# A change to a kernel

A Trainium2 kernel in raw Bass. Each change is traced through the code before it is run; then its result is given, and at the end why.

## The inputs

From the reference program:

~~~python
kernel_name = 'mk_vit_tower_cls_d2_tok_img768_r4_f15d80'
~~~

The reference program's inputs, by name, type and shape:

~~~text
x: float32 [16, 3, 96, 96]
cls_tok: float32 [1, 1, 192]
L0_tok_W: float32 [192, 768]
L0_tok_b: float32 [192]
L0_attn_qkv_w: float32 [576, 192]
L0_attn_qkv_b: float32 [576]
L0_attn_grassman_scale: float32 []
L0_attn_conv_w: float32 [12, 24]
L0_attn_conv_b: float32 [12]
L0_attn_proj_w: float32 [192, 192]
L0_attn_proj_b: float32 [192]
L0_ffn_W1_w: float32 [192, 576]
L0_ffn_W1_b: float32 [576]
L0_ffn_W2_w: float32 [192, 192]
L0_ffn_W2_b: float32 [192]
L0_ffn_r_w: float32 [192, 8]
L0_ffn_r_b: float32 [8]
L0_ffn_fc_w: float32 [8, 192, 768]
L0_ffn_fc_b: float32 [8, 768]
L0_ffn_proj_w: float32 [8, 768, 192]
L0_ffn_proj_b: float32 [8, 192]
L0_ffn_ln1_w: float32 [192]
L0_ffn_ln1_b: float32 [192]
L0_ffn_ln2_w: float32 [192]
L0_ffn_ln2_b: float32 [192]
L1_attn_w_qkv: float32 [576, 192]
L1_attn_w_proj: float32 [192, 192]
L1_attn_b_proj: float32 [192]
L1_ffn_w_router: float32 [192, 8]
L1_ffn_wi: float32 [8, 192, 768]
L1_ffn_wo: float32 [8, 768, 192]
~~~

## The kernel

This version passes the check below. Parts that the changes do not touch are left out, as marked.

~~~python
from contextlib import ExitStack
import numpy as np
import concourse.bass as bass
from concourse import mybir
F32 = mybir.dt.float32
U32 = mybir.dt.uint32
I32 = mybir.dt.int32
ALU = mybir.AluOpType
ACT = mybir.ActivationFunctionType
AX = mybir.AxisListType.X
IMAGES, TOKENS, DIM, HEADS, HD = 16, 37, 192, 12, 16
PATCHES = 36
T = IMAGES // 2
HALF = 64
KC = 2
C = DIM // KC
HC = HEADS // KC
PAIRS = HC // 2
COLS = T * TOKENS
ALLC = 2 * COLS
PK = 6
FF = 768
FC = FF // 128
EXPERTS = 8
NCH = 10
CH = 4
NP = NCH * CH
CAP = 23
SLOTS = T * CAP
MATS = 2 * 2 * KC * T
R_QKVB = 0
R_PROJB = R_QKVB + 3 * DIM
R_W1B = R_PROJB + DIM
R_W2B = R_W1B + 2 * DIM
R_RB = R_W2B + DIM
R_BP = R_RB + EXPERTS
R_ALL = R_BP + DIM
Q_QKB = 0
Q_VB = Q_QKB + 4
# ... lines 40 to 43 left out
Q_PB = Q_LN2B + 2
Q_FCB = Q_PB + 2 * EXPERTS
Q_GS = Q_FCB + FC * EXPERTS
Q_CB = Q_GS + 1
Q_CW = Q_CB + 1
Q_TB = Q_CW + 2 * HEADS
Q_CLS = Q_TB + KC
Q_ALL = Q_CLS + KC
K_ID = 0
K_TRI = K_ID + 128
K_VALID = K_TRI + 128
K_ONE = K_VALID + 128
K_II = K_ONE + 128
K_PAIR = K_II + 64
K_NEG = K_PAIR + 32
K_HEAD = K_NEG + 32
K_E1 = K_HEAD + HC
K_DN = K_E1 + 128
K_I8 = K_DN + NCH
K_I23 = K_I8 + EXPERTS
K_EYE = K_I23 + CAP
K_HALF = K_EYE + 256
K_POW2 = K_HALF + 2
K_ALL = K_POW2 + EXPERTS
def vit_tower(nc, patches, tok_w, rows, cols, consts, qkv_w, proj_w, w1, w2, r_w, fc_w, pr_w,
              qkv2_w, proj2_w, router_w, wi, wo, scratch, out):
    ctx = ExitStack()
    with ctx:
        def sb(name, shape, dt=F32):
            return ctx.enter_context(nc.sbuf_tensor(name, shape, dt))
        def sem(name):
            return ctx.enter_context(nc.semaphore(name))
        def bc(ap, axis, n):
            v = ap.unsqueeze(axis)
            shape = list(v.shape)
            shape[axis] = n
            return v.broadcast_to(shape)
        PS = ctx.enter_context(nc.psum_tensor("PS", [128, 8, 512], F32))
        P = sb("P", [128, 2 * FC * ALLC])
        Q = sb("Q", [128, 8192])
        M = sb("M", [128, T * CH * 128])
        h = sb("h", [128, T, DIM])
        xn = sb("xn", [128, T, DIM])
        XT = sb("XT", [128, KC, T * 128])
        x1T = sb("x1T", [128, KC, ALLC])
        acc = sb("acc", [128, KC, ALLC])
        ytmp = sb("ytmp", [128, 2, COLS])
        row = sb("row", [128, R_ALL])
        col = sb("col", [128, Q_ALL])
        con = sb("con", [128, K_ALL])
        qkT = sb("qkT", [128, MATS, NP])
        qt = sb("qt", [128, MATS, NP])
        vpad = sb("vpad", [128, T, HEADS * 32])
# ... lines 97 to 106 left out
        wo_sb = sb("wo_sb", [128, 2, FC * DIM])
# ... lines 108 to 112 left out
        def sm(*shape):
            n = int(np.prod(shape))
            v = small[:, at[0]:at[0] + n]
            at[0] += n
            if len(shape) == 1:
                return v
            names = "abcd"[:len(shape)]
            return v.rearrange(f"p ({' '.join(names)}) -> p {' '.join(names)}",
                               **{x: s for x, s in zip(names, shape)})
# ... lines 122 to 145 left out
        wrec = sm(32)
# ... lines 147 to 149 left out
        gsc = sm(KC)
        gbi = sm(KC)
        xbar = sm(KC, IMAGES)
# ... lines 153 to 164 left out
        Gb = sb("Gb", [128, EXPERTS, IMAGES])
# ... lines 166 to 175 left out
        BD = P[:, 0:MATS * 32].rearrange("p (m c) -> p m c", m=MATS)
        S2 = P[:, 0:T * 8 * TOKENS].rearrange("p (t n) -> p t n", t=T)
        attnT = P[:, 2368:2368 + T * 512].rearrange("p (t n) -> p t n", t=T)
        BD2 = P[:, 0:32 * 32].rearrange("p (m c) -> p m c", m=32)
        oS = P[:, 3072:3072 + 32 * TOKENS].rearrange("p (m n) -> p m n", m=32)
        O = P[:, 4256:4256 + T * DIM].rearrange("p (t d) -> p t d", t=T)
        hT = [P[:, b * FC * ALLC:(b + 1) * FC * ALLC].rearrange("p (f n) -> p f n", f=FC) for b in range(2)]
        A = Q[:, 0:T * 2 * DIM].rearrange("p (t n) -> p t n", t=T)
        Gs = Q[:, 3072:5120].rearrange("p (m n) -> p m n", m=MATS)
        E = Q[:, 5120:6656].rearrange("p (a r c) -> p a r c", a=3, r=16)
# ... lines 186 to 195 left out
        GE = EXPERTS * CAP
# ... lines 197 to 200 left out
        BLK = M[:, 0:16 * C].rearrange("p (j c) -> p j c", j=16)
# ... lines 202 to 210 left out
        head = [con[0:C, K_HEAD + i:K_HEAD + i + 1] for i in range(HC)]
        eye = con[:, K_EYE:K_EYE + 256].rearrange("p (r c) -> p r c", r=16)
        XTi = XT[0:C, :, :].rearrange("p k (t a n) -> p k t a n", a=2, n=HALF)
        def xt_round(r):
            return r if r < 2 else r + 1
        def xt_bank(e, b):
            return 4 + b if e in (0, 2) else b % 2
        def qk_bank(t):
            return 2 + t % 6
        def emb_in(kc, nh):
            return PS[0:C, 4 + 2 * nh + kc, 0:8 * PATCHES].rearrange("p (x n) -> p x n", n=PATCHES)
        def emb_out(kc, nh):
            return XT[0:C, kc, nh * 512:(nh + 1) * 512].rearrange("p (x n) -> p x n", n=HALF)[:, :, 1:TOKENS]
        def cq(i, p=C, n=1):
            return col[0:p, i:i + n]
        def qb_out(a, hd):
            return Qblk[0:C, a, :, :, :].rearrange("p m c x -> p (m c) x")[:, :, hd * NCH:(hd + 1) * NCH]
        def qb_in(a):
            return qt[0:C, a * 32:a * 32 + 16, :].rearrange("p m (c n) -> p (m c) n", c=CH)
        s_col, s_ident, s_const, s_row, s_attw, s_ffnw, s_l1w = [
            sem(n) for n in ("s_col", "s_ident", "s_const", "s_row", "s_attw", "s_ffnw", "s_l1w")]
        s_w = [sem("s_w0"), sem("s_w1")]
        s_v = [sem("s_v0"), sem("s_v1")]
        s_patk = [sem(f"s_patk{k}") for k in range(PK)]
        s_tokw = [sem(f"s_tokw{k}") for k in range(PK)]
        dchain, achain, pchain = sem("dchain"), sem("achain"), sem("pchain")
        s_zero = sem("s_zero")
# ... lines 238 to 246 left out
        s_chan, s_chanv = sem("s_chan"), sem("s_chanv")
        s_gram, s_gramv = sem("s_gram"), sem("s_gramv")
        s_et, s_etv, s_tv = sem("s_et"), sem("s_etv"), sem("s_tv")
        s_piv, s_sq, s_blk = sem("s_piv"), sem("s_sq"), sem("s_blk")
        s_lc, s_inv = sem("s_lc"), sem("s_inv")
        s_back, s_bda, s_bdv = sem("s_back"), sem("s_bda"), sem("s_bdv")
        s_qt, s_qte = sem("s_qt"), sem("s_qte")
        s_qba, s_qbv, s_qbp = sem("s_qba"), sem("s_qbv"), sem("s_qbp")
        s_mixw, s_mixr, s_mix1 = sem("s_mixw"), sem("s_mixr"), sem("s_mix1")
        s_dots, s_s2, s_mixp, s_mixe = sem("s_dots"), sem("s_s2"), sem("s_mixp"), sem("s_mixe")
        s_sub, s_exp, s_att = sem("s_sub"), sem("s_exp"), sem("s_att")
        s_atp, s_atT = sem("s_atp"), sem("s_atT")
        s_av, s_oT = sem("s_av"), sem("s_oT")
        s_prj, s_h = sem("s_prj"), sem("s_h")
        s_w_ps, s_wsub, s_wexp, s_wT = sem("s_w_ps"), sem("s_wsub"), sem("s_wexp"), sem("s_wT")
        s_wv, s_os, s_scr, s_scr2 = sem("s_wv"), sem("s_os"), sem("s_scr"), sem("s_scr2")
        s_otp, s_ot = sem("s_otp"), sem("s_ot")
        s_zb = sem("s_zb")
        s_w2p, s_s = sem("s_w2p"), sem("s_s")
        s_gst, s_gps, s_gva, s_gsd, s_gsc = sem("s_gst"), sem("s_gps"), sem("s_gva"), sem("s_gsd"), sem("s_gsc")
        s_x1p, s_x1 = sem("s_x1p"), sem("s_x1")
        s_xbar, s_rps, s_nm, s_ge, s_gd, s_gbp, s_gb = [
            sem(n) for n in ("s_xbar", "s_rps", "s_nm", "s_ge", "s_gd", "s_gbp", "s_gb")]
        s_fcb, s_hp, s_gelu, s_ytmp, s_acc, s_edone = [
            sem(n) for n in ("s_fcb", "s_hp", "s_gelu", "s_ytmp", "s_acc", "s_edone")]
        s_used = sem("s_used")
        s_x2, s_x2p = sem("s_x2"), sem("s_x2p")
        s_q2, s_q2e, s_kv2, s_kv2e = sem("s_q2"), sem("s_q2e"), sem("s_kv2"), sem("s_kv2e")
        s_kvp, s_kvm, s_bd3, s_o2, s_o2e = sem("s_kvp"), sem("s_kvm"), sem("s_bd3"), sem("s_o2"), sem("s_o2e")
        s_lg, s_lsub, s_lexp, s_m12, s_rk = [sem(n) for n in ("s_lg", "s_lsub", "s_lexp", "s_m12", "s_rk")]
        s_disp, s_comb, s_xip, s_xin, s_ctp, s_ct = [
# ... lines 278 to 280 left out
        def is_used(bits, expert):
            return ((bits >> expert) & 1) != 0
        block = ctx.enter_context(nc.Block())
        @block.sync
        def _(sp):
            for k in range(PK):
                sp.dma_start(tokw[:, k, :], tok_w[:, k, :]).then_inc(s_tokw[k], 16)
                sp.dma_start(patT[:, k, :], patches[:, k, :]).then_inc(s_patk[k], 16)
            sp.dma_start(col[:, :], cols[:, :]).then_inc(s_col, 16)
            sp.dma_start(con[:, 0:K_TRI], consts[:, 0:K_TRI]).then_inc(s_ident, 16)
            sp.dma_start(con[:, K_TRI:K_ALL], consts[:, K_TRI:K_ALL]).then_inc(s_const, 16)
# ... lines 292 to 297 left out
            for b in range(2):
                sp.dma_start(wi_sb[0:C, b, :], fc_w[b, :, :]).then_inc(s_w[b], 16)
                sp.dma_start(wo_sb[:, b, :], pr_w[b, :, :]).then_inc(s_v[b], 16)
            sp.dma_start(qkv2w[0:C, :, :], qkv2_w[:, :, :]).then_inc(s_l1w, 16)
            sp.dma_start(proj2w[0:C, :, :], proj2_w[:, :, :]).then_inc(s_l1w, 16)
            sp.dma_start(routw[0:C, :, :], router_w[:, :, :]).then_inc(s_l1w, 16)
            for i in range(4):
                a, kc = divmod(i, 2)
                sp.wait_ge(s_os, i + 1)
                sp.dma_start(scratch[:, a, kc].rearrange("t p n -> p t n"),
                             oS[0:C, i * 8:(i + 1) * 8, :]).then_inc(s_scr, 16)
            sp.wait_ge(s_scr, 64)
            sp.wait_ge(s_zero, 6)
            back = scratch.rearrange("t a k p n -> t a (k p n)").rearrange("t a (m d) -> a m t d", d=DIM)
            for a in range(2):
                sp.dma_start(O[a * HALF:a * HALF + 36, :, :], back[a, 0:36]).then_inc(s_scr2, 16)
                sp.dma_start(O[a * HALF + 36:a * HALF + 37, :, :], back[a, 36:37]).then_inc(s_scr2, 16)
            for b in range(2):
                sp.wait_ge(s_w[b], 16)
                sp.wait_ge(s_v[b], 16)
            sp.wait_ge(s_used, 1)
            bits = sp.value_load(used_bits[0:1, 0:1], min_val=0, max_val=255)
            with sp.Fori(1, EXPERTS // 2) as it:
                for b in range(2):
                    with sp.If(is_used(bits, it * 2 + b)):
                        sp.wait_ge(s_edone, it * 2 + (b - 1))
                        sp.dma_start(wi_sb[0:C, b, :], fc_w[it * 2 + b, :, :]).then_inc(s_w[b], 16)
                        sp.dma_start(wo_sb[:, b, :], pr_w[it * 2 + b, :, :]).then_inc(s_v[b], 16)
                    with sp.Else():
                        sp.wait_ge(s_edone, it * 2 + (b - 1))
                        sp.sem_inc(s_w[b], 16)
                        sp.sem_inc(s_v[b], 16)
            with sp.Fori(0, EXPERTS // 2) as it:
                for b in range(2):
                    sp.wait_ge(s_edone, it * 2 + (EXPERTS + b - 1))
                    sp.dma_start(wi_sb[0:C, b, :], wi[it * 2 + b, :, :]).then_inc(s_w[b], 16)
                    sp.dma_start(wo_sb[:, b, :], wo[it * 2 + b, :, :]).then_inc(s_v[b], 16)
            for t in range(T):
                sp.wait_ge(s_res, t + 1)
                for a in range(2):
                    sp.dma_start(out[2 * t + a, :, :], h[a * HALF:a * HALF + TOKENS, t, :]).then_inc(s_out, 16)
            sp.wait_ge(s_out, 16 * IMAGES)
        @block.gpsimd
        def _(po):
            n = [0]
            def link(ins):
                n[0] += 1
                ins.then_inc(pchain, 1)
                po.wait_ge(pchain, n[0])
            po.memset(eps, 1e-5)
            po.memset(eps12, 1e-12).then_inc(s_zero, 1)
            for kc in range(KC):
                last = po.memset(XTi[:, kc, :, :, TOKENS:HALF], 0.0)
            last.then_inc(s_xpad, 1)
            po.memset(vpad[:, :, :], 0.0).then_inc(s_zero, 1)
            po.memset(qkT[:, :, :], 0.0).then_inc(s_zero, 1)
            po.memset(mixT[:, :, :], 0.0).then_inc(s_zero, 1)
            po.memset(BLK, 0.0).then_inc(s_zero, 1)
            po.wait_ge(s_col, 16)
            for kc in range(KC):
# ... lines 358 to 367 left out
            F = E[:, :, :, 16:32]
# ... lines 369 to 386 left out
        def _(pe):
            def transposes(r, tiles=range(T)):
                for t in tiles:
                    pe.wait_ge(s_xn, r * T + t + 1)
                    if r >= 1 and t >= 4:
                        pe.wait_ge(s_xt, 4 * xt_round(r) + t // 2 - 1)
                    for kc in range(KC):
                        last = pe.transpose(PS[0:C, xt_bank(xt_round(r), t // 2),
                                               kc * 256 + (t % 2) * 128:kc * 256 + (t % 2) * 128 + 128],
                                            xn[:, t, kc * C:(kc + 1) * C], ident)
                    if t % 2:
                        last.then_inc(s_xtp, 1)
            def projection(ready, per_half, w):
                for t in range(T):
                    if t % 4 == 0:
                        pe.wait_ge(ready, per_half * (t // 4 + 1))
                    for kc in range(KC):
                        last = pe.matmul(PS[:, t, 0:DIM], XT[0:C, kc, t * 128:(t + 1) * 128], w[0:C, kc, :],
                                         start=(kc == 0), stop=(kc == 1))
                    last.then_inc(s_prj, 1)
# ... lines 407 to 488 left out
                for p in range(PAIRS):
                    last = pe.matmul(PS[32 * p:32 * p + 32, j // 8, (j % 8) * 64:(j % 8) * 64 + 64],
                                     BLK[:, j, 32 * p:32 * p + 32], con[:, K_II:K_II + 64], start=True, stop=True)
            last.then_inc(s_back, 1)
            pe.wait_ge(s_bda, 1)
            pe.wait_ge(s_bdv, 1)
            for b in range(8):
                for i in range(8):
                    m = b * 8 + i
                    for p in range(PAIRS):
                        last = pe.matmul(PS[32 * p:32 * p + 32, b, i * NP:(i + 1) * NP],
                                         BD[32 * p:32 * p + 32, m, :], qkT[32 * p:32 * p + 32, m, :], start=True, stop=True)
                last.then_inc(s_qt, 1)
            pe.wait_ge(s_qte, 8)
            pe.wait_ge(s_qba, 1)
            pe.wait_ge(s_qbv, 1)
            pe.wait_ge(s_qbp, 2)
            for t in range(T + 1):
                if t < T:
                    if t >= 4:
                        pe.wait_ge(s_mixe, t - 3)
                    for c in range(CH):
# ... lines 511 to 607 left out
            for t in range(T):
                pe.wait_ge(s_s, t + 1)
                for kc in range(KC):
                    last = pe.transpose(PS[0:C, 4 + t // 2, kc * 256 + (t % 2) * 128:kc * 256 + (t % 2) * 128 + 128],
                                        xn[:, t, kc * C:(kc + 1) * C], ident)
            last.then_inc(s_x1p, 1)
            pe.wait_ge(s_gst, 1)
            pe.matmul(PS[:, 0, 0:2], con[:, K_VALID:K_VALID + 128], gst, start=True, stop=True).then_inc(s_gps, 1)
            pe.wait_ge(s_xbar, 1)
            for kc in range(KC):
                last = pe.matmul(PS[0:IMAGES, 1, 0:EXPERTS], xbar[0:C, kc, :], rw[0:C, kc, :],
# ... lines 619 to 626 left out
            with pe.Fori(0, EXPERTS // 2) as it:
                for b in range(2):
                    with pe.If(is_used(bits, it * 2 + b)):
                        pe.wait_ge(s_w[b], it * 16 + 16)
                        for i in range(2 * FC):
                            f, nh = divmod(i, 2)
                            if i >= 4:
                                pe.wait_ge(s_gelu, it * 24 + (b * 12 + i - 3))
                            for kc in range(KC):
                                last = pe.matmul(PS[:, i % 4, 0:COLS],
                                                 wi_sb[0:C, b, kc * FF + f * 128:kc * FF + (f + 1) * 128],
                                                 x1T[0:C, kc, nh * COLS:(nh + 1) * COLS], start=(kc == 0), stop=(kc == 1))
                            last.then_inc(s_hp, 1)
                        pe.wait_ge(s_v[b], it * 16 + 16)
                        pe.wait_ge(s_acc, it * 8 + (4 * b + 1))
                        for f in range(FC):
                            pe.wait_ge(s_gelu, it * 24 + (b * 12 + 2 * f + 2))
                            for kc in range(KC):
                                for nh in range(2):
                                    last = pe.matmul(PS[0:C, 4 + kc * 2 + nh, 0:COLS],
                                                     wo_sb[:, b, f * DIM + kc * C:f * DIM + (kc + 1) * C],
                                                     hT[b][:, f, nh * COLS:(nh + 1) * COLS],
                                                     start=(f == 0), stop=(f == FC - 1))
                        last.then_inc(s_edone, 1)
                    with pe.Else():
                        pe.drain().then_inc(s_hp, 2 * FC)
                        pe.drain().then_inc(s_edone, 1)
            pe.wait_ge(s_gst, 2)
            pe.matmul(PS[:, 0, 0:2], con[0:C, K_ONE:K_ONE + 128], gst[0:C], start=True, stop=True).then_inc(s_gps, 1)
            pe.wait_ge(s_x2, 2)
            for t in range(T):
                for kc in range(KC):
                    last = pe.matmul(PS[:, t, kc * C:(kc + 1) * C], XT[0:C, kc, t * 128:(t + 1) * 128], id96,
                                     start=True, stop=True, is_transpose=True)
                last.then_inc(s_x2p, 1)
            def k_v(tiles):
                for t in tiles:
                    pe.wait_ge(s_xt, 12 + t // 2 + 1)
                    if t >= 6:
                        pe.wait_ge(s_kv2e, t - 5)
                    else:
                        pe.wait_ge(s_h, T + t + 3)
                    for kc in range(KC):
                        last = pe.matmul(PS[:, qk_bank(t), 0:2 * DIM], XT[0:C, kc, t * 128:(t + 1) * 128],
                                         qkv2w[0:C, kc, DIM:3 * DIM], start=(kc == 0), stop=(kc == 1))
                    last.then_inc(s_kv2, 1)
# ... lines 673 to 784 left out
        def _(ac):
            n = [0]
            def link(ins):
                n[0] += 1
                ins.then_inc(achain, 1)
                ac.wait_ge(achain, n[0])
            def evac_xt(r, banks):
                for b in banks:
                    ac.wait_ge(s_xtp, r * 4 + b + 1)
                    ac.activation(XT[0:C, :, b * 256:(b + 1) * 256],
                                  PS[0:C, xt_bank(r, b), :].rearrange("p (k x) -> p k x", k=KC), ACT.Copy).then_inc(s_xt, 1)
            def sqrt_ln(r, hf):
                ac.wait_ge(s_var, 2 * r + hf + 1)
                ac.activation(sd[:, 4 * hf:4 * hf + 4], mv[:, 4 * hf:4 * hf + 4, 1], ACT.Sqrt, bias=eps).then_inc(s_sd, 1)
            preloads = [0]
            def preload(func):
                preloads[0] += 1
                ac.activation(dummies[:, preloads[0] - 1:preloads[0]], eps, func)
            ac.wait_ge(s_zero, 4)
            preload(ACT.Sqrt)
            ac.wait_ge(s_col, 16)
            for nh in range(2):
                ac.wait_ge(s_emb, 2 * nh + 1)
                ac.activation(emb_out(0, nh), emb_in(0, nh), ACT.Identity, bias=cq(Q_TB, C)).then_inc(s_ea, 1)
            for t in range(T):
                ac.wait_ge(s_emt, t + 1)
                ac.activation(h[:, t, :], PS[:, t % 4, 0:DIM], ACT.Copy).then_inc(s_hcopy, 1)
            for hf in range(2):
                sqrt_ln(0, hf)
# ... lines 814 to 821 left out
            for s in range(4):
                ac.wait_ge(s_gram, s + 1)
                ac.activation(Gs[0:C, s * 16:(s + 1) * 16, :], PS[0:C, s, :].rearrange("p (m x) -> p m x", m=16),
                              ACT.Copy).then_inc(s_gramv, 1)
            for b in range(2):
                ac.wait_ge(s_et, b + 1)
# ... lines 828 to 838 left out
            preload(ACT.Exp)
            ac.wait_ge(s_back, 1)
            src = PS[0:C, 0, :].rearrange("p (j m) -> p m j", j=8)
            for par in range(2):
                last = ac.activation(BD[0:C, :, par * 16:par * 16 + 8], src, ACT.Copy, scale=parity[par])
            last.then_inc(s_bda, 1)
            for b in range(0, 8, 2):
                ac.wait_ge(s_qt, b + 1)
                ac.activation(qt[0:C, b * 8:(b + 1) * 8, :], PS[0:C, b, 0:320].rearrange("p (m n) -> p m n", m=8),
                              ACT.Copy).then_inc(s_qte, 1)
            ac.wait_ge(s_qte, 8)
            for hd in (4, 5):
                for a in range(2):
                    last = ac.activation(qb_out(a, hd), qb_in(a), ACT.Copy, scale=head[hd])
            last.then_inc(s_qba, 1)
            def mix_evac(t):
                ac.wait_ge(s_mixp, t + 1)
                ac.activation(Mx[:, t, :, :, 0:TOKENS].rearrange("p c a n -> p (c a) n"),
                              PS[:, t % 4, 0:8 * TOKENS].rearrange("p (x n) -> p x n", n=TOKENS), ACT.Identity,
                              bias=convb).then_inc(s_mixe, 1)
            def exp_pair(u):
                ac.wait_ge(s_sub, u + 1)
                v = Mx[:, 2 * u:2 * u + 2, :, :, 0:TOKENS].rearrange("p t c a n -> p (t c a) n")
                ac.activation(v, v, ACT.Exp).then_inc(s_exp, 1)
# ... lines 863 to 872 left out
            for t in range(T + 1):
                if t < T:
                    ac.wait_ge(s_atp, t + 1)
                    ac.activation(attnT[:, t, :], PS[:, 4 + t % 2, :], ACT.Copy).then_inc(s_atT, 1)
                if t == 1:
                    preload(ACT.Sqrt)
# ... lines 879 to 892 left out
            for i in range(4):
                ac.wait_ge(s_chan, 8 + i + 1)
                ac.activation(vT[0:C, i * 8:(i + 1) * 8, :], PS[0:C, 4 + i, 0:COLS].rearrange("p (t n) -> p t n", t=T),
                              ACT.Identity, bias=cq(Q_VB + i % 2)).then_inc(s_chanv, 1)
            for a in range(2):
                ac.wait_ge(s_wsub, a + 1)
                ac.activation(Wm[0:C, a * 16:(a + 1) * 16, :], Wm[0:C, a * 16:(a + 1) * 16, :], ACT.Exp)\
                  .then_inc(s_wexp, 1)
            preload(ACT.Sqrt)
            ac.wait_ge(s_zero, 6)
            for b in range(4):
                ac.wait_ge(s_wv, b + 1)
                ac.activation(oS[0:C, b * 8:(b + 1) * 8, :], PS[0:C, 2 + b, 0:COLS].rearrange("p (t n) -> p t n", t=T),
                              ACT.Copy).then_inc(s_os, 1)
            evac_xt(2, range(4))
            ac.wait_ge(s_gva, 1)
            ac.activation(gg[:, 3:4], gg[:, 2:3], ACT.Sqrt, bias=eps12).then_inc(s_gsd, 1)
            preload(ACT.Exp)
            ac.wait_ge(s_x1p, 1)
            ac.wait_ge(s_gsc, 1)
            for b in range(4):
                for kc in range(KC):
                    last = ac.activation(
                        x1T[0:C, kc, b * 148:(b + 1) * 148].rearrange("p (x n) -> p x n", n=TOKENS),
                        PS[0:C, 4 + b, kc * 256:(kc + 1) * 256].rearrange("p (x n) -> p x n", n=HALF)[:, :, 0:TOKENS],
                        ACT.Identity, bias=gbi[0:C, kc:kc + 1], scale=gsc[0:C, kc:kc + 1])
            last.then_inc(s_x1, 1)
            ac.wait_ge(s_nm, 1)
            ac.activation(ga[0:IMAGES, :], sc16[0:IMAGES, :], ACT.Exp).then_inc(s_ge, 1)
            preload(ACT.Gelu_apprx_tanh)
            ac.wait_ge(s_gbp, 1)
            ac.activation(Gb[0:C, :, :].rearrange("p e b -> p (e b)"), PS[0:C, 2, 0:128], ACT.Copy).then_inc(s_gb, 1)
            ac.wait_ge(s_used, 1)
            bits = ac.value_load(used_bits[0:1, 0:1], min_val=0, max_val=255)
            with ac.Fori(0, EXPERTS // 2) as it:
                for b in range(2):
                    with ac.If(is_used(bits, it * 2 + b)):
                        ac.activation(fcb[:, b, :], fcball[:, it * 2 + b, :], ACT.Copy).then_inc(s_fcb, 1)
                        ac.wait_ge(s_fcb, it * 2 + (b + 1))
                        for i in range(2 * FC):
                            f, nh = divmod(i, 2)
                            ac.wait_ge(s_hp, it * 24 + (b * 12 + i + 1))
                            ac.activation(hT[b][:, f, nh * COLS:(nh + 1) * COLS], PS[:, i % 4, 0:COLS],
                                          ACT.Gelu_apprx_tanh,
                                          bias=fcb[:, b, f:f + 1]).then_inc(s_gelu, 1)
                    with ac.Else():
                        ac.drain().then_inc(s_gelu, 2 * FC)
                        ac.drain().then_inc(s_fcb, 1)
            preload(ACT.Sqrt)
            ac.wait_ge(s_gva, 2)
            ac.activation(gg[:, 3:4], gg[:, 2:3], ACT.Sqrt, bias=eps12).then_inc(s_gsd, 1)
            ac.wait_ge(s_gsc, 2)
            for kc in range(KC):
                ac.activation(XT[0:C, kc, :].rearrange("p (x n) -> p x n", n=HALF)[:, :, 0:TOKENS],
                              acc[0:C, kc, :].rearrange("p (x n) -> p x n", n=TOKENS), ACT.Identity,
                              bias=gbi[0:C, kc:kc + 1], scale=gsc[0:C, kc:kc + 1]).then_inc(s_x2, 1)
            sqrt_ln(2, 0)
            def kv_out(tiles):
                for t in tiles:
                    ac.wait_ge(s_kv2, t + 1)
                    ac.activation(A[:, t, :], PS[:, qk_bank(t), 0:2 * DIM], ACT.Copy)
                    ac.activation(Aabs[:, t, :], PS[:, qk_bank(t), 0:DIM], ACT.Abs).then_inc(s_kv2e, 1)
# ... lines 955 to 996 left out
        def _(ve):
            n = [0]
            def link(ins):
                n[0] += 1
                ins.then_inc(dchain, 1)
                ve.wait_ge(dchain, n[0])
            def scale_tiles(r, hf):
                ts = range(4 * hf, 4 * hf + 4)
                for t in ts:
                    last = ve.bn_aggr(mv[:, t, :], stats[:, t, :])
                last.then_inc(s_var, 1)
                ve.wait_ge(s_sd, 2 * r + hf + 1)
                link(ve.reciprocal(rstd[:, 4 * hf:4 * hf + 4], sd[:, 4 * hf:4 * hf + 4]))
                for t in ts:
                    ve.tensor_scalar(xn[:, t, :], h[:, t, :], mv[:, t, 0:1], rstd[:, t:t + 1], ALU.subtract,
                                     ALU.mult).then_inc(s_xn, 1)
            def normalise_embedding(hf):
                for t in range(4 * hf, 4 * hf + 4):
                    ve.wait_ge(s_hcopy, t + 1)
                    last = ve.bn_stats(stats[:, t, :], h[:, t, :])
                link(last)
                scale_tiles(0, hf)
            def residual_norm(r, done, base):
                for hf in range(2):
                    for t in range(4 * hf, 4 * hf + 4):
                        ve.wait_ge(done, base + t + 1)
                        ve.tensor_tensor(h[:, t, :], PS[:, t, 0:DIM], h[:, t, :], ALU.add).then_inc(s_h, 1)
                        if t % 4:
                            ve.wait_ge(s_h, (r - 1) * T + t)
                            ve.bn_stats(stats[:, t - 1, :], h[:, t - 1, :])
                    ve.wait_ge(s_h, (r - 1) * T + 4 * hf + 4)
                    link(ve.bn_stats(stats[:, 4 * hf + 3, :], h[:, 4 * hf + 3, :]))
                    scale_tiles(r, hf)
# ... lines 1030 to 1052 left out
            def mark(ins):
                n[0] += 1
                ins.then_inc(dchain, 1)
                return n[0]
# ... lines 1057 to 1119 left out
            link(ve.scalar_tensor_tensor(nsg, tsg, 1.0, rs3, ALU.add, ALU.mult))
            ve.wait_ge(s_zero, 5)
            ve.wait_ge(s_inv, 1)
            for par in range(2):
# ... lines 1124 to 1126 left out
            last.then_inc(s_blk, 1)
            ve.wait_ge(s_back, 1)
            src = PS[0:C, 1, :].rearrange("p (j m) -> p m j", j=8)
            for par in range(2):
                last = ve.tensor_scalar(BD[0:C, :, par * 16 + 8:par * 16 + 16], src, parity[par], None, ALU.mult)
            last.then_inc(s_bdv, 1)
            for b in range(1, 8, 2):
                ve.wait_ge(s_qt, b + 1)
                ve.tensor_copy(qt[0:C, b * 8:(b + 1) * 8, :], PS[0:C, b, 0:320].rearrange("p (m n) -> p m n", m=8))\
                  .then_inc(s_qte, 1)
            ve.wait_ge(s_qte, 8)
            for hd in range(4):
                for a in range(2):
                    last = ve.tensor_scalar(qb_out(a, hd), qb_in(a), head[hd], None, ALU.mult)
            last.then_inc(s_qbv, 1)
            for u in range(5):
                if u < 4:
                    v = Mx[:, 2 * u:2 * u + 2, :, :, 0:TOKENS].rearrange("p t c a n -> p (t c a) n")
                    m = mx[:, 2 * u:2 * u + 2, :].rearrange("p t x -> p (t x)")
                    ve.wait_ge(s_mixe, 2 * u + 2)
                    link(ve.tensor_reduce(m, v, AX, ALU.max))
                    ve.tensor_tensor(v, v, bc(m, 2, TOKENS), ALU.subtract).then_inc(s_sub, 1)
                if u >= 1:
                    b = u - 1
# ... lines 1151 to 1155 left out
                    link(ve.reciprocal(q, m))
                    ve.tensor_tensor(v, v, bc(q, 2, TOKENS), ALU.mult).then_inc(s_att, 1)
            ve.wait_ge(s_hb, 1)
            residual_norm(1, s_prj, 0)
# ... lines 1160 to 1163 left out
            for a in range(2):
# ... lines 1165 to 1168 left out
                                             bc(con[0:C, K_NEG:K_NEG + 32], 1, 16), ALU.mult, ALU.add))
                link(ve.tensor_reduce(wmax[0:C, a * 16:(a + 1) * 16], w, AX, ALU.max))
                ve.tensor_tensor(w, w, bc(wmax[0:C, a * 16:(a + 1) * 16], 2, 32), ALU.subtract).then_inc(s_wsub, 1)
            for a in range(2):
                w = Wm[0:C, a * 16:(a + 1) * 16, :]
                ve.wait_ge(s_wexp, a + 1)
                link(ve.tensor_reduce(wsum[0:C, a * 16:(a + 1) * 16], w, AX, ALU.add))
                link(ve.reciprocal(wrec[0:C, a * 16:(a + 1) * 16], wsum[0:C, a * 16:(a + 1) * 16]))
                link(ve.tensor_tensor(w, w, bc(wrec[0:C, a * 16:(a + 1) * 16], 2, 32), ALU.mult))
                ve.transpose(BD2[0:C, a * 16:(a + 1) * 16, :], w).then_inc(s_wT, 1)
            ve.wait_ge(s_zb, 1)
            for t in range(T):
                ve.wait_ge(s_w2p, t + 1)
                ve.tensor_tensor(xn[:, t, :], PS[:, t % 4, 0:DIM], xn[:, t, :], ALU.add).then_inc(s_s, 1)
                if t >= 1:
                    ve.wait_ge(s_s, t)
# ... lines 1185 to 1187 left out
            NALL = float(IMAGES * TOKENS * DIM)
            def global_norm(r, p, parts, bank, wcol, bcol):
                link(ve.bn_aggr(gmv[0:p], stats[0:p].rearrange("p t x -> p (t x)")[:, 0:parts]))
                ve.tensor_copy(gst[0:p, 0:1], gmv[0:p, 0:1])
                link(ve.tensor_tensor(gg[0:p, 0:1], gmv[0:p, 0:1], gmv[0:p, 0:1], ALU.mult))
                ve.tensor_tensor(gst[0:p, 1:2], gg[0:p, 0:1], gmv[0:p, 1:2], ALU.add).then_inc(s_gst, 1)
                ve.wait_ge(s_gps, r + 1)
                used = 2 * TOKENS if p == 128 else p
                link(ve.tensor_scalar(gg[:, 0:2], PS[:, bank, 0:2], 1.0 / used, None, ALU.mult))
                link(ve.tensor_tensor(gg[:, 2:3], gg[:, 0:1], gg[:, 0:1], ALU.mult))
                link(ve.tensor_tensor(gg[:, 2:3], gg[:, 1:2], gg[:, 2:3], ALU.subtract))
                ve.tensor_scalar(gg[:, 2:3], gg[:, 2:3], NALL / (NALL - 1.0), None, ALU.mult).then_inc(s_gva, 1)
                ve.wait_ge(s_gsd, r + 1)
                link(ve.reciprocal(gg[:, 4:5], gg[:, 3:4]))
                link(ve.tensor_scalar(gsc[0:C], cq(wcol, C, KC), gg[0:C, 4:5], None, ALU.mult))
                link(ve.tensor_scalar(gbi[0:C], gsc[0:C], gg[0:C, 0:1], None, ALU.mult))
                ve.tensor_tensor(gbi[0:C], cq(bcol, C, KC), gbi[0:C], ALU.subtract).then_inc(s_gsc, 1)
            global_norm(0, 128, T * 6, 0, Q_LN1W, Q_LN1B)
            ve.wait_ge(s_x1, 1)
            ve.tensor_reduce(xbar[0:C], x1T[0:C, :, :].rearrange("p k (b n) -> p (k b) n", n=TOKENS)
                             .rearrange("p (k b) n -> p k b n", k=KC), AX, ALU.add).then_inc(s_xbar, 1)
            ve.tensor_copy(acc[0:C, :, :], x1T[0:C, :, :])
            ve.wait_ge(s_rps, 1)
            link(ve.scalar_tensor_tensor(sc16[0:IMAGES], PS[0:IMAGES, 1, 0:EXPERTS], 1.0 / TOKENS,
                                         row[0:IMAGES, R_RB:R_RB + EXPERTS], ALU.mult, ALU.add))
            link(ve.tensor_reduce(gone[0:IMAGES, 0:1], sc16[0:IMAGES], AX, ALU.max))
            ve.tensor_scalar(sc16[0:IMAGES], sc16[0:IMAGES], gone[0:IMAGES, 0:1], None, ALU.subtract).then_inc(s_nm, 1)
            ve.wait_ge(s_ge, 1)
            link(ve.tensor_reduce(gone[0:IMAGES, 1:2], ga[0:IMAGES], AX, ALU.add))
# ... lines 1217 to 1233 left out
            ve.wait_ge(s_used, 1)
            bits = ve.value_load(used_bits[0:1, 0:1], min_val=0, max_val=255)
            ve.sem_inc(s_acc, 1)
            with ve.Fori(0, EXPERTS // 2) as it:
                for b in range(2):
                    with ve.If(is_used(bits, it * 2 + b)):
                        ve.wait_ge(s_edone, it * 2 + (b + 1))
                        for i in range(4):
                            kc, nh = divmod(i, 2)
                            y = ytmp[0:C, i % 2, :]
                            g = Gb[0:C, it * 2 + b, nh * 8:(nh + 1) * 8]
                            ve.scalar_tensor_tensor(y.rearrange("p (x n) -> p x n", n=TOKENS),
                                                    PS[0:C, 4 + i, 0:COLS].rearrange("p (x n) -> p x n", n=TOKENS),
                                                    col[0:C, it * 4 + (Q_PB + b * 2 + kc)].unsqueeze(1),
                                                    bc(g, 2, TOKENS), ALU.add, ALU.mult).then_inc(s_ytmp, 1)
                            ve.wait_ge(s_ytmp, it * 8 + (b * 4 + i + 1))
                            ve.tensor_tensor(acc[0:C, kc, nh * COLS:(nh + 1) * COLS],
                                             acc[0:C, kc, nh * COLS:(nh + 1) * COLS], y, ALU.add).then_inc(s_acc, 1)
                    with ve.Else():
                        ve.drain().then_inc(s_acc, 4)
                        ve.drain().then_inc(s_ytmp, 4)
            ve.wait_ge(s_acc, 4 * EXPERTS + 1)
            for i in range(4):
                kc, nh = divmod(i, 2)
# ... lines 1258 to 1279 left out
            link(ve.tensor_reduce(lmax, lg, AX, ALU.max))
            ve.tensor_tensor(pr[:, :, :], lg, bc(lmax, 2, EXPERTS), ALU.subtract).then_inc(s_lsub, 1)
            ve.wait_ge(s_lexp, 1)
            link(ve.tensor_reduce(lmax, pr[:, :, :], AX, ALU.add))
# ... lines 1284 to 1338 left out
    for hd in range(HEADS):
# ... lines 1340 to 1351 left out
    def chunks(w, parts, size):
        return w.reshape(parts, size, -1).transpose(1, 0, 2)
# ... lines 1354 to 1389 left out
def kernel(**inputs):
    import concourse.bacc as bacc
    from concourse.bass_utils import run_bass_kernel_spmd
    arrays = {f"in_{k}": np.ascontiguousarray(v) for k, v in layout({k: np.asarray(v) for k, v in inputs.items()}).items()}
    nc = bacc.Bacc("TRN2", target_bir_lowering=False, num_devices=1)
    args = [nc.dram_tensor(k, v.shape, mybir.dt.from_np(v.dtype), kind="ExternalInput").ap() for k, v in arrays.items()]
    scratch = nc.dram_tensor("scratch", (T, 2, KC, C, TOKENS), F32, kind="Internal").ap()
    out = nc.dram_tensor("out_0", (IMAGES, TOKENS, DIM), F32, kind="ExternalOutput").ap()
    vit_tower(nc, *args, scratch, out)
    return run_bass_kernel_spmd(nc, [arrays], core_ids=[0]).results[0]["out_0"]
~~~

## The check

Each version is built for the chip and then run in the instruction-level simulator with its race detector on. The run must end, and the outputs must be finite and agree with the reference within bounds. A version can fail by a data race, a semaphore race, a deadlock, NaN or inf, wrong values, a read of memory that it has not written, or a refusal by the build. The simulator fills memory that was never written with NaN and refuses most reads of bytes that still belong to an earlier tile.

## Change 1, to the kernel above

~~~diff
--- before.py
+++ after.py
@@ -221,12 +221,17 @@
             return PS[0:C, 4 + 2 * nh + kc, 0:8 * PATCHES].rearrange("p (x n) -> p x n", n=PATCHES)
         def emb_out(kc, nh):
             return XT[0:C, kc, nh * 512:(nh + 1) * 512].rearrange("p (x n) -> p x n", n=HALF)[:, :, 1:TOKENS]
+        def x1_in(b, kc):
+            return PS[0:C, 4 + b, kc * 256:(kc + 1) * 256].rearrange("p (x n) -> p x n", n=HALF)[:, :, 0:TOKENS]
+        def x1_out(b, kc):
+            return x1T[0:C, kc, b * 148:(b + 1) * 148].rearrange("p (x n) -> p x n", n=TOKENS)
         def cq(i, p=C, n=1):
             return col[0:p, i:i + n]
         def qb_out(a, hd):
             return Qblk[0:C, a, :, :, :].rearrange("p m c x -> p (m c) x")[:, :, hd * NCH:(hd + 1) * NCH]
         def qb_in(a):
             return qt[0:C, a * 32:a * 32 + 16, :].rearrange("p m (c n) -> p (m c) n", c=CH)
+        QK_BANKS = (0, 1, 4, 5, 2, 3, 6, 7)
         s_col, s_ident, s_const, s_row, s_attw, s_ffnw, s_l1w = [
             sem(n) for n in ("s_col", "s_ident", "s_const", "s_row", "s_attw", "s_ffnw", "s_l1w")]
         s_w = [sem("s_w0"), sem("s_w1")]
@@ -250,7 +255,8 @@
         s_piv, s_sq, s_blk = sem("s_piv"), sem("s_sq"), sem("s_blk")
         s_lc, s_inv = sem("s_lc"), sem("s_inv")
         s_back, s_bda, s_bdv = sem("s_back"), sem("s_bda"), sem("s_bdv")
-        s_qt, s_qte = sem("s_qt"), sem("s_qte")
+        s_qt = sem("s_qt")
+        s_qea, s_qed = sem("s_qea"), sem("s_qed")
         s_qba, s_qbv, s_qbp = sem("s_qba"), sem("s_qbv"), sem("s_qbp")
         s_mixw, s_mixr, s_mix1 = sem("s_mixw"), sem("s_mixr"), sem("s_mix1")
         s_dots, s_s2, s_mixp, s_mixe = sem("s_dots"), sem("s_s2"), sem("s_mixp"), sem("s_mixe")
@@ -259,7 +265,8 @@
         s_av, s_oT = sem("s_av"), sem("s_oT")
         s_prj, s_h = sem("s_prj"), sem("s_h")
         s_w_ps, s_wsub, s_wexp, s_wT = sem("s_w_ps"), sem("s_wsub"), sem("s_wexp"), sem("s_wT")
-        s_wv, s_os, s_scr, s_scr2 = sem("s_wv"), sem("s_os"), sem("s_scr"), sem("s_scr2")
+        s_wv, s_os, s_scr2 = sem("s_wv"), sem("s_os"), sem("s_scr2")
+        s_scr = [sem("s_scr0"), sem("s_scr1")]
         s_otp, s_ot = sem("s_otp"), sem("s_ot")
         s_zb = sem("s_zb")
         s_w2p, s_s = sem("s_w2p"), sem("s_s")
@@ -267,8 +274,8 @@
         s_x1p, s_x1 = sem("s_x1p"), sem("s_x1")
         s_xbar, s_rps, s_nm, s_ge, s_gd, s_gbp, s_gb = [
             sem(n) for n in ("s_xbar", "s_rps", "s_nm", "s_ge", "s_gd", "s_gbp", "s_gb")]
-        s_fcb, s_hp, s_gelu, s_ytmp, s_acc, s_edone = [
-            sem(n) for n in ("s_fcb", "s_hp", "s_gelu", "s_ytmp", "s_acc", "s_edone")]
+        s_fcb, s_hp, s_gelu, s_yp, s_ytmp, s_acc, s_edone = [
+            sem(n) for n in ("s_fcb", "s_hp", "s_gelu", "s_yp", "s_ytmp", "s_acc", "s_edone")]
         s_used = sem("s_used")
         s_x2, s_x2p = sem("s_x2"), sem("s_x2p")
         s_q2, s_q2e, s_kv2, s_kv2e = sem("s_q2"), sem("s_q2e"), sem("s_kv2"), sem("s_kv2e")
@@ -305,11 +312,11 @@
                 a, kc = divmod(i, 2)
                 sp.wait_ge(s_os, i + 1)
                 sp.dma_start(scratch[:, a, kc].rearrange("t p n -> p t n"),
-                             oS[0:C, i * 8:(i + 1) * 8, :]).then_inc(s_scr, 16)
-            sp.wait_ge(s_scr, 64)
+                             oS[0:C, i * 8:(i + 1) * 8, :]).then_inc(s_scr[a], 16)
             sp.wait_ge(s_zero, 6)
             back = scratch.rearrange("t a k p n -> t a (k p n)").rearrange("t a (m d) -> a m t d", d=DIM)
             for a in range(2):
+                sp.wait_ge(s_scr[a], 32)
                 sp.dma_start(O[a * HALF:a * HALF + 36, :, :], back[a, 0:36]).then_inc(s_scr2, 16)
                 sp.dma_start(O[a * HALF + 36:a * HALF + 37, :, :], back[a, 36:37]).then_inc(s_scr2, 16)
             for b in range(2):
@@ -492,16 +499,17 @@
             last.then_inc(s_back, 1)
             pe.wait_ge(s_bda, 1)
             pe.wait_ge(s_bdv, 1)
-            for b in range(8):
+            for b in QK_BANKS:
                 for i in range(8):
                     m = b * 8 + i
                     for p in range(PAIRS):
                         last = pe.matmul(PS[32 * p:32 * p + 32, b, i * NP:(i + 1) * NP],
                                          BD[32 * p:32 * p + 32, m, :], qkT[32 * p:32 * p + 32, m, :], start=True, stop=True)
                 last.then_inc(s_qt, 1)
-            pe.wait_ge(s_qte, 8)
-            pe.wait_ge(s_qba, 1)
-            pe.wait_ge(s_qbv, 1)
+            pe.wait_ge(s_qea, 4)
+            pe.wait_ge(s_qed, 4)
+            pe.wait_ge(s_qba, 2)
+            pe.wait_ge(s_qbv, 2)
             pe.wait_ge(s_qbp, 2)
             for t in range(T + 1):
                 if t < T:
@@ -639,17 +647,21 @@
                             last.then_inc(s_hp, 1)
                         pe.wait_ge(s_v[b], it * 16 + 16)
                         pe.wait_ge(s_acc, it * 8 + (4 * b + 1))
-                        for f in range(FC):
-                            pe.wait_ge(s_gelu, it * 24 + (b * 12 + 2 * f + 2))
-                            for kc in range(KC):
-                                for nh in range(2):
-                                    last = pe.matmul(PS[0:C, 4 + kc * 2 + nh, 0:COLS],
-                                                     wo_sb[:, b, f * DIM + kc * C:f * DIM + (kc + 1) * C],
-                                                     hT[b][:, f, nh * COLS:(nh + 1) * COLS],
-                                                     start=(f == 0), stop=(f == FC - 1))
-                        last.then_inc(s_edone, 1)
+                        for i in range(4):
+                            kc, nh = divmod(i, 2)
+                            for f in range(FC):
+                                if i == 0:
+                                    pe.wait_ge(s_gelu, it * 24 + (b * 12 + 2 * f + 2))
+                                last = pe.matmul(PS[0:C, 4 + i, 0:COLS],
+                                                 wo_sb[:, b, f * DIM + kc * C:f * DIM + (kc + 1) * C],
+                                                 hT[b][:, f, nh * COLS:(nh + 1) * COLS],
+                                                 start=(f == 0), stop=(f == FC - 1))
+                            last.then_inc(s_yp, 1)
+                        pe.wait_ge(s_yp, it * 8 + (4 * b + 4))
+                        pe.sem_inc(s_edone, 1)
                     with pe.Else():
                         pe.drain().then_inc(s_hp, 2 * FC)
+                        pe.drain().then_inc(s_yp, 4)
                         pe.drain().then_inc(s_edone, 1)
             pe.wait_ge(s_gst, 2)
             pe.matmul(PS[:, 0, 0:2], con[0:C, K_ONE:K_ONE + 128], gst[0:C], start=True, stop=True).then_inc(s_gps, 1)
@@ -842,15 +854,18 @@
             for par in range(2):
                 last = ac.activation(BD[0:C, :, par * 16:par * 16 + 8], src, ACT.Copy, scale=parity[par])
             last.then_inc(s_bda, 1)
-            for b in range(0, 8, 2):
-                ac.wait_ge(s_qt, b + 1)
-                ac.activation(qt[0:C, b * 8:(b + 1) * 8, :], PS[0:C, b, 0:320].rearrange("p (m n) -> p m n", m=8),
-                              ACT.Copy).then_inc(s_qte, 1)
-            ac.wait_ge(s_qte, 8)
-            for hd in (4, 5):
-                for a in range(2):
-                    last = ac.activation(qb_out(a, hd), qb_in(a), ACT.Copy, scale=head[hd])
-            last.then_inc(s_qba, 1)
+            for n, b in enumerate(QK_BANKS):
+                if n % 2 == 0:
+                    ac.wait_ge(s_qt, n + 1)
+                    ac.activation(qt[0:C, b * 8:(b + 1) * 8, :], PS[0:C, b, 0:320].rearrange("p (m n) -> p m n", m=8),
+                                  ACT.Copy).then_inc(s_qea, 1)
+                elif n < 4:
+                    a = n // 2
+                    ac.wait_ge(s_qea, a + 1)
+                    ac.wait_ge(s_qed, a + 1)
+                    for hd in (4, 5):
+                        last = ac.activation(qb_out(a, hd), qb_in(a), ACT.Copy, scale=head[hd])
+                    last.then_inc(s_qba, 1)
             def mix_evac(t):
                 ac.wait_ge(s_mixp, t + 1)
                 ac.activation(Mx[:, t, :, :, 0:TOKENS].rearrange("p c a n -> p (c a) n"),
@@ -899,23 +914,16 @@
                 ac.activation(Wm[0:C, a * 16:(a + 1) * 16, :], Wm[0:C, a * 16:(a + 1) * 16, :], ACT.Exp)\
                   .then_inc(s_wexp, 1)
             preload(ACT.Sqrt)
-            ac.wait_ge(s_zero, 6)
-            for b in range(4):
-                ac.wait_ge(s_wv, b + 1)
-                ac.activation(oS[0:C, b * 8:(b + 1) * 8, :], PS[0:C, 2 + b, 0:COLS].rearrange("p (t n) -> p t n", t=T),
-                              ACT.Copy).then_inc(s_os, 1)
             evac_xt(2, range(4))
             ac.wait_ge(s_gva, 1)
             ac.activation(gg[:, 3:4], gg[:, 2:3], ACT.Sqrt, bias=eps12).then_inc(s_gsd, 1)
             preload(ACT.Exp)
             ac.wait_ge(s_x1p, 1)
             ac.wait_ge(s_gsc, 1)
-            for b in range(4):
+            for b in range(2):
                 for kc in range(KC):
-                    last = ac.activation(
-                        x1T[0:C, kc, b * 148:(b + 1) * 148].rearrange("p (x n) -> p x n", n=TOKENS),
-                        PS[0:C, 4 + b, kc * 256:(kc + 1) * 256].rearrange("p (x n) -> p x n", n=HALF)[:, :, 0:TOKENS],
-                        ACT.Identity, bias=gbi[0:C, kc:kc + 1], scale=gsc[0:C, kc:kc + 1])
+                    last = ac.activation(x1_out(b, kc), x1_in(b, kc), ACT.Identity, bias=gbi[0:C, kc:kc + 1],
+                                         scale=gsc[0:C, kc:kc + 1])
             last.then_inc(s_x1, 1)
             ac.wait_ge(s_nm, 1)
             ac.activation(ga[0:IMAGES, :], sc16[0:IMAGES, :], ACT.Exp).then_inc(s_ge, 1)
@@ -1130,15 +1138,17 @@
             for par in range(2):
                 last = ve.tensor_scalar(BD[0:C, :, par * 16 + 8:par * 16 + 16], src, parity[par], None, ALU.mult)
             last.then_inc(s_bdv, 1)
-            for b in range(1, 8, 2):
-                ve.wait_ge(s_qt, b + 1)
+            for i in range(4):
+                b = QK_BANKS[2 * i + 1]
+                ve.wait_ge(s_qt, 2 * i + 2)
                 ve.tensor_copy(qt[0:C, b * 8:(b + 1) * 8, :], PS[0:C, b, 0:320].rearrange("p (m n) -> p m n", m=8))\
-                  .then_inc(s_qte, 1)
-            ve.wait_ge(s_qte, 8)
-            for hd in range(4):
-                for a in range(2):
-                    last = ve.tensor_scalar(qb_out(a, hd), qb_in(a), head[hd], None, ALU.mult)
-            last.then_inc(s_qbv, 1)
+                  .then_inc(s_qed, 1)
+                if i < 2:
+                    ve.wait_ge(s_qed, i + 1)
+                    ve.wait_ge(s_qea, i + 1)
+                    for hd in range(4):
+                        last = ve.tensor_scalar(qb_out(i, hd), qb_in(i), head[hd], None, ALU.mult)
+                    last.then_inc(s_qbv, 1)
             for u in range(5):
                 if u < 4:
                     v = Mx[:, 2 * u:2 * u + 2, :, :, 0:TOKENS].rearrange("p t c a n -> p (t c a) n")
@@ -1172,10 +1182,14 @@
             for a in range(2):
                 w = Wm[0:C, a * 16:(a + 1) * 16, :]
                 ve.wait_ge(s_wexp, a + 1)
+                ve.transpose(BD2[0:C, a * 16:(a + 1) * 16, :], w).then_inc(s_wT, 1)
                 link(ve.tensor_reduce(wsum[0:C, a * 16:(a + 1) * 16], w, AX, ALU.add))
                 link(ve.reciprocal(wrec[0:C, a * 16:(a + 1) * 16], wsum[0:C, a * 16:(a + 1) * 16]))
-                link(ve.tensor_tensor(w, w, bc(wrec[0:C, a * 16:(a + 1) * 16], 2, 32), ALU.mult))
-                ve.transpose(BD2[0:C, a * 16:(a + 1) * 16, :], w).then_inc(s_wT, 1)
+            ve.wait_ge(s_zero, 6)
+            for b in range(4):
+                ve.wait_ge(s_wv, b + 1)
+                ve.tensor_tensor(oS[0:C, b * 8:(b + 1) * 8, :], PS[0:C, 2 + b, 0:COLS].rearrange("p (t n) -> p t n", t=T),
+                                 bc(wrec[0:C, b * 8:(b + 1) * 8], 2, TOKENS), ALU.mult).then_inc(s_os, 1)
             ve.wait_ge(s_zb, 1)
             for t in range(T):
                 ve.wait_ge(s_w2p, t + 1)
@@ -1203,9 +1217,17 @@
                 link(ve.tensor_scalar(gbi[0:C], gsc[0:C], gg[0:C, 0:1], None, ALU.mult))
                 ve.tensor_tensor(gbi[0:C], cq(bcol, C, KC), gbi[0:C], ALU.subtract).then_inc(s_gsc, 1)
             global_norm(0, 128, T * 6, 0, Q_LN1W, Q_LN1B)
+            ve.wait_ge(s_gsc, 1)
+            ve.wait_ge(s_x1p, 1)
+            for b in range(2, 4):
+                for kc in range(KC):
+                    last = ve.tensor_scalar(x1_out(b, kc), x1_in(b, kc), gsc[0:C, kc:kc + 1], gbi[0:C, kc:kc + 1],
+                                            ALU.mult, ALU.add)
+            link(last)
+            x1i = x1T[0:C, :, :].rearrange("p k (b n) -> p k b n", n=TOKENS)
+            ve.tensor_reduce(xbar[0:C, :, 8:16], x1i[:, :, 8:16], AX, ALU.add)
             ve.wait_ge(s_x1, 1)
-            ve.tensor_reduce(xbar[0:C], x1T[0:C, :, :].rearrange("p k (b n) -> p (k b) n", n=TOKENS)
-                             .rearrange("p (k b) n -> p k b n", k=KC), AX, ALU.add).then_inc(s_xbar, 1)
+            ve.tensor_reduce(xbar[0:C, :, 0:8], x1i[:, :, 0:8], AX, ALU.add).then_inc(s_xbar, 1)
             ve.tensor_copy(acc[0:C, :, :], x1T[0:C, :, :])
             ve.wait_ge(s_rps, 1)
             link(ve.scalar_tensor_tensor(sc16[0:IMAGES], PS[0:IMAGES, 1, 0:EXPERTS], 1.0 / TOKENS,
@@ -1237,18 +1259,22 @@
             with ve.Fori(0, EXPERTS // 2) as it:
                 for b in range(2):
                     with ve.If(is_used(bits, it * 2 + b)):
-                        ve.wait_ge(s_edone, it * 2 + (b + 1))
-                        for i in range(4):
-                            kc, nh = divmod(i, 2)
-                            y = ytmp[0:C, i % 2, :]
-                            g = Gb[0:C, it * 2 + b, nh * 8:(nh + 1) * 8]
-                            ve.scalar_tensor_tensor(y.rearrange("p (x n) -> p x n", n=TOKENS),
-                                                    PS[0:C, 4 + i, 0:COLS].rearrange("p (x n) -> p x n", n=TOKENS),
-                                                    col[0:C, it * 4 + (Q_PB + b * 2 + kc)].unsqueeze(1),
-                                                    bc(g, 2, TOKENS), ALU.add, ALU.mult).then_inc(s_ytmp, 1)
-                            ve.wait_ge(s_ytmp, it * 8 + (b * 4 + i + 1))
-                            ve.tensor_tensor(acc[0:C, kc, nh * COLS:(nh + 1) * COLS],
-                                             acc[0:C, kc, nh * COLS:(nh + 1) * COLS], y, ALU.add).then_inc(s_acc, 1)
+                        for i in range(5):
+                            if i < 4:
+                                kc, nh = divmod(i, 2)
+                                y = ytmp[0:C, i % 2, :]
+                                g = Gb[0:C, it * 2 + b, nh * 8:(nh + 1) * 8]
+                                ve.wait_ge(s_yp, it * 8 + (b * 4 + i + 1))
+                                ve.scalar_tensor_tensor(y.rearrange("p (x n) -> p x n", n=TOKENS),
+                                                        PS[0:C, 4 + i, 0:COLS].rearrange("p (x n) -> p x n", n=TOKENS),
+                                                        col[0:C, it * 4 + (Q_PB + b * 2 + kc)].unsqueeze(1),
+                                                        bc(g, 2, TOKENS), ALU.add, ALU.mult).then_inc(s_ytmp, 1)
+                            if i >= 1:
+                                kc, nh = divmod(i - 1, 2)
+                                y = ytmp[0:C, (i - 1) % 2, :]
+                                ve.wait_ge(s_ytmp, it * 8 + (b * 4 + i))
+                                ve.tensor_tensor(acc[0:C, kc, nh * COLS:(nh + 1) * COLS],
+                                                 acc[0:C, kc, nh * COLS:(nh + 1) * COLS], y, ALU.add).then_inc(s_acc, 1)
                     with ve.Else():
                         ve.drain().then_inc(s_acc, 4)
                         ve.drain().then_inc(s_ytmp, 4)
~~~

### Trace

1. The diff, hunk by hunk.
 - Adds helpers `x1_in` (PSUM banks 4–7), `x1_out` (x1T) and `QK_BANKS`.
 - Splits `s_qte` into `s_qea` and `s_qed`, splits `s_scr` by `a`, and adds `s_yp`.
 - SP: the scratch stores count per `a`; each read-back waits 32.
 - PE: qt banks run in the order 0,1,4,5,2,3,6,7, and the waits become 4, 4, 2, 2.
 - PE experts: output loop is i outer, f inner; `s_yp` per bank; `sem_inc(s_edone)`.
 - ACT: qt evacuation and head copies interleave; the oS evacuation goes; x1 keeps banks 4 and 5.
 - DVE: the same interleave; the transpose precedes normalisation; oS is scaled by `wrec`; x1 banks 6 and 7; the xbar reduce splits; the expert accumulate is skewed by one.

2. qt counts. Does each `qb_in(a)` see finished banks? `qb_in(0)` is m 0–15, banks 0 and 1; `qb_in(1)` is m 32–47, banks 4 and 5. ACT takes n=0,2,4,6: banks 0,4,2,6 at `s_qt` 1,3,5,7. DVE takes banks 1,5,3,7 at 2,4,6,8. At n=1 ACT waits `s_qea` 1 and `s_qed` 1 (banks 0, 1); at n=3 both 2 (banks 4, 5). n=5 and n=7 fall through. DVE at i=0 and i=1 waits the same pairs. Single-writer semaphores on FIFO engines make each count name one set of copies. Totals are 4, 4, 2, 2, matching PE's waits.

3. Can ACT and DVE block each other there? DVE increments `s_qed` to i+1 before it waits for `s_qea` i+1, and ACT increments `s_qea` before it waits for `s_qed`. PE writes all eight banks without waiting on either. There is no cycle, and evacuated banks are not rewritten until PE has `s_qea` 4 and `s_qed` 4. Qblk is now written before the last qt banks are done; its declaration is left out, so an alias cannot be checked. The printed chain puts these writes after `s_back` and the BD work.

4. A Python name: ACT has `n = [0]`, and `link` reads that variable with `n[0] += 1`. The new `for n, b in enumerate(QK_BANKS):` in the same function rebinds `n` to an int, 7 at the end. A later ACT call of `link` would raise a TypeError while building. After the loop the printed ACT lines call or define `evac_xt`, `sqrt_ln`, `preload`, `mix_evac`, `exp_pair` and `kv_out`; the printed bodies among these use no `link`, and order through named semaphores. Some later ACT lines are left out, so this remains a risk but is not shown to be met.

5. Scratch. i=0,1 add 16 each to `s_scr[0]`, i=2,3 to `s_scr[1]`. A wait at 32 is the full sum of both stores, as the Trainium skill's DMA page demands: only the full increment means that the data has landed. The view `back[a]` reads only that `a` of scratch. The O write begins after all four `s_os` waits, because SP issues all stores first. O is P columns 4256–5791 and oS 3072–4255, so the outstanding store of a=1 is not overwritten.

6. Deferred normalisation. `BD2` is now the block transpose of the exponentials. With BD2 stationary, output row j sums over c of w[j, m, c]·v, so its divisor is `wsum[j, m]`: same partition, same m. oS slots b*8 to b*8+7 use `wrec` b*8 to b*8+7. The matmul lines are left out; the a/kc/t order of the oS stores agrees with this indexing. Masked blocks stay near zero after exp, so the algebra is unchanged. `w` is only read by the transpose and the reduce; both reciprocals are linked before use.

7. oS engine move. DVE waits `s_zero` 6 and `s_wv` b+1, takes one PSUM input and one SBUF broadcast, and writes fp32 SBUF. SP still sees `s_os` 1..4. DVE does this before `s_zb` and the `s_w2p` waits; `s_w2p` depends on O, which depends on `s_os`, so that order is the one needed. ACT's removed waits guarded only its oS writes; `evac_xt(2)` has `s_xtp`.

8. x1 split. ACT reads banks 4, 5 and writes x1T columns 0–295; DVE reads banks 6, 7 and writes 296–591. Bank collision is excluded by different banks. `s_x1p` follows the last transpose; DVE waits its own `s_gsc` 1 for gbi. `link(last)` settles the DVE half before the reduce of images 8–15; `s_x1` settles ACT's half before images 0–7. The second reduce carries `s_xbar`, after the first on a FIFO engine. PE reads xbar and then x1T behind `s_xbar` 1, which covers both halves.

9. Expert matmuls. For i=0, f=0..5 waits gelu 2..12 above the base, so all hT is present for i=1..3. Each bank 4+i holds one group, started at f=0, and groups are in different banks. Expert e waits `s_acc` 4e+1, thus all earlier bank reads and acc updates. `s_yp` rises by 4 in either branch: bases 0, 4, 8, …, 28. PE waits 4e+4 before `sem_inc(s_edone, 1)`, so this sequencer increment is a real completion signal; SP's weight reload remains safe.

10. DVE skew. i=0: y0 into slot 0. i=1: y1 into slot 1, wait `s_ytmp` base+1, add slot 0. i=2: y2 into slot 0. The write directly follows the add that read slot 0; is that a hazard? Both are adjacent on VectorE, which the skill calls strict FIFO. The stale data it warns of is a read after a write; here an older read precedes a newer write, and the newer write emerges from the same pipe only after the older inputs have entered it. i=4 adds slot 1 after base+4. Last expert: `s_ytmp` 32, `s_acc` 33, as the final wait expects.

11. Bank sharing in that loop: DVE reads 4+i after `s_yp` base+i+1 while PE writes 5+i or later. The first add of expert e+1 reads acc behind `s_yp`, itself behind PE's `s_acc` wait, so the old read-after-write order across experts survives. Skipped experts use drains: PE adds 4 to `s_yp`, DVE 4 to both of its counts.

12. Weighing. No printed line breaks an order or a count. The riskiest new access is the rewrite of ytmp slot 0 at i=2, closed by FIFO order on VectorE. The rebinding of `n` would be a build failure if an unseen later ACT line calls `link`; that, and an unseen alias of Qblk, are the doubts left. A pass is forecast.

Verdict before the run: it passes the check (chance of passing: 73 in 100).

### Result

The version failed with a data race.

~~~text
RaceCondition: Single-core race (core 0)
WRITE(ytmp) without proper synchronization with prior op READ(ytmp) which is DVE instruction #399, but this WRITE is only synchronized with DVE instructions through #397.
Prior Instruction I-4029 : DVE TensorTensor wait:S[s_ytmp]>=R[DVE_tmp_4000] out=[dt.float32@acc_set:[[1184, 96], [1, 296]]] in=[dt.float32@acc_set:[[1184, 96], [1, 296]], dt.float32@ytmp_set:[[592, 96], [1, 296]]] op=AluOpType.add  update:S[s_acc]++1
Current Instruction I-4033 : DVE TensorScalarPtr out=[dt.float32@ytmp_set:[[592, 96], [1, 296]]] in=[dt.float32@PS_set+3072:[[4096, 96], [1, 296]], dt.float32@col_set:R[DVE_tmp_4038][[108, 96], [1, 1]], dt.float32@Gb_set:R[DVE_tmp_4016][[128, 96], [1, 8], [0, 37]]] op0=AluOpType.add reverse0=False op1=AluOpType.mult reverse1=False apply_transpose=False is_tensor_scalar_addr=False is_scalar_tensor_tensor=True is_tensor_tensor_scan=False negate_second_output=False  update:S[s_ytmp]++1
~~~

## Trying a fix

The message says that a write of ytmp (I-4033, scalar_tensor_tensor) is not synchronized with its read by the add I-4029, DVE #399; the write's synchronization reaches only #397. Per expert DVE now issues y0, y1, a wait for `s_ytmp` base+1, add 0, then y2 into slot 0. That wait covers y0 only, so nothing orders y2 after add 0's read; step 10 accepted queue order instead. The skewed `for i in range(5):` set it off: before, the wait for y1 followed add 0 and covered it. At i=3, y3 meets add 1 in slot 1 likewise. A repair can wait for add i-2 before y i. `s_acc` counts it: one initial increment, earlier experts' four each, then i-1 adds, hence it*8 + 4b + i. This keeps the skew and two slots.

~~~diff
--- before.py
+++ after.py
@@ -1265,4 +1265,6 @@
                                 y = ytmp[0:C, i % 2, :]
                                 g = Gb[0:C, it * 2 + b, nh * 8:(nh + 1) * 8]
+                                if i >= 2:
+                                    ve.wait_ge(s_acc, it * 8 + (b * 4 + i))
                                 ve.wait_ge(s_yp, it * 8 + (b * 4 + i + 1))
                                 ve.scalar_tensor_tensor(y.rearrange("p (x n) -> p x n", n=TOKENS),
~~~

At i=2 and i=3 the new wait covers the add that last read the slot, and that add is already issued, so no deadlock arises. Across experts, PE's `s_acc` wait and then `s_yp` order slots 0 and 1. Skipped experts still add four, and DVE alone raises `s_acc`. The remaining risks are extra register-valued waits in the loop and a later fault hidden by this one, such as a left-out line meeting the rebound `n`; the build's success makes that last one unlikely. Chance of passing: 90 in 100.

The patched version passed the check.

The pass confirms that waits on `s_acc` for add i-2 at i=2 and i=3 satisfy the race detector, and that no later fault was hidden; the patched version was not run on a chip. It cures the fault with the order needed, keeping the skew and both slots. What it gives up is the freedom to issue y2 before add 0 has finished, and y3 before add 1 has. The two waits were tested only together.

## Why change 1 failed

The rule that decides the case comes from the message: on one engine too, here VectorE, a compute instruction's write over bytes that an earlier compute instruction reads needs a wait that covers that read, or an explicit drain between them.

The old order y0, add0, y1, add1, y2 was protected: y1 stood after add0 in the queue, and DVE waited on y1's `s_ytmp` increment before it issued y2.

On the chip: unclear. The stale data measured on the Trainium skill's VectorE page is that of a read after a write, and the pair here is a write after a read.

The trace in hindsight. Step 10 found the exact pair and closed it: "the newer write emerges from the same pipe only after the older inputs have entered it". That took queue order for completion and assumed that the checker accepts it. The printed code gave a hint against the first, though for reads after writes: DVE waits on its own `s_ytmp` before every add, and uses `link` to wait on its own chain. Asking which increment says that the slot 0 add is finished would have given `s_acc`, on which nothing in the skewed body waits.

Step 11's cross-expert argument holds for the printed lines, and the patched version passed with it unchanged: PE waits `s_acc` before the matmuls that raise `s_yp`. Step 12's "No printed line breaks an order" and its "closed by FIFO order on VectorE" fall with step 10. Step 4's rebinding of `n` did not stop the build, since the simulator ran; the patched version leaves it unchanged.

To carry over. When a loop over a two-slot buffer is skewed so that the reader runs one step late, list for each slot the last read before the next write, and find the wait that orders the write after that read. Its increment may come from the read, from a later compute instruction of the same engine, or from another engine that has itself waited for one of these, as `s_yp` does here across experts. Queue order on VectorE did not satisfy the checker here.
